# A change to a kernel

A Trainium2 kernel in raw Bass. Each change is traced through the code before it is run; then its result is given, and at the end why.

## The inputs

From the reference program:

~~~python
kernel_name = 'mk_xattn_ffn_d1_seqx_r4_0881f4'
~~~

The reference program's inputs, by name, type and shape:

~~~text
x: float32 [4, 512, 512]
ctx_512: float32 [4, 512, 128]
L0_xattn_Wq: float32 [128, 128]
L0_xattn_Wk: float32 [128, 128]
L0_xattn_gamma_raw: float32 []
L0_ffn_router_weight: float32 [16, 512]
L0_ffn_router_bias: float32 [16]
L0_ffn_gate_up_proj: float32 [16, 512, 1024]
L0_ffn_gate_up_proj_bias: float32 [16, 1024]
L0_ffn_down_proj: float32 [16, 512, 512]
L0_ffn_down_proj_bias: float32 [16, 512]
~~~

## The kernel

This version passes the check below. Parts that the changes do not touch are left out, as marked.

~~~python
import concourse.bass as bass
from concourse import mybir
from contextlib import ExitStack
P = 128
NB, N, H = 4, 512, 512
C = 128
HEADS = 4
E, TOP_K, D = 16, 4, 512
RT = N // P
NT = NB * RT
TOKENS = NB * N
HC = H // P
# ... lines 13 to 20 left out
AIM = KEEP - 4.5
BIG = 2.0 ** 100
UNROLL = 4
FROZEN = UNROLL
EARLY = NB - 1
TILES = -(-(TOKENS * TOP_K // P + E - 1 + FROZEN) // UNROLL) * UNROLL
SLOTS = E * TOKENS
GU = 2 * D
WIDE = GU + H
TABLE = TILES + 4
LAPS = TILES // UNROLL
SURE = TOKENS * TOP_K // P // UNROLL - 1
# ... lines 33 to 39 stand in the diff
DIRECT = FROZEN + 1
X_UNIT = 2.0 ** 11
def across_dma(T):
    return T - DIRECT + 1
def xattn_moe_kernel(nc, x, ctx_in, wq, wk, gamma_raw, rw, rb, gup, gupb, dwn, dwnb, out):
    f32r = mybir.dt.float32r
    fp32, u32, i32 = mybir.dt.float32, mybir.dt.uint32, mybir.dt.int32
    fp16 = mybir.dt.float16
    ALU = mybir.AluOpType
    ACT = mybir.ActivationFunctionType
    AX = mybir.AxisListType
    x_v = x.rearrange("b (r p) h -> p (b r) h", p=P)
# ... lines 52 to 56 left out
    slot_d = nc.dram_tensor("slot_rows", [SLOTS + P, 2], u32, kind="Internal").ap()
    ctx = ExitStack()
    with ctx:
        def sb(name, shape, dt=fp32):
            return ctx.enter_context(nc.sbuf_tensor(name, shape, dt))
        def sem(name):
            return ctx.enter_context(nc.semaphore(name))
# ... lines 64 to 72 left out
        ps_rw = ps_m[:, 128:128 + HC * E]
# ... lines 74 to 80 left out
        raw_w = sb("raw_w", [P, HC, WIDE])
        bgu = sb("bgu", [P, 3, GU])
        gslot = sb("gslot", [P, UNROLL, 2], u32)
# ... lines 84 to 90 left out
        half_bytes = 2 * HC * WIDE * 4
# ... lines 92 to 102 left out
        w = tile_sb("w", [P, 2, 2, HC, WIDE], f32r)
# ... lines 104 to 106 left out
        xh, xl = tile_sb("xh", [P, 2, H], f32r), tile_sb("xl", [P, 2, H], f32r)
# ... lines 108 to 129 left out
        rwT = sb("rwT", [P, HC * E])
# ... lines 131 to 159 left out
        pads = (SLOTS + P) // P
# ... lines 161 to 163 left out
        xn2 = sb("xn2", [P, RT, N])
# ... lines 165 to 173 left out
        ek = sb("ek", [P, RT, TOP_K])
        dl = sb("dl", [P, RT, TOP_K])
        ex = sb("ex", [P, RT, TOP_K])
        ex_n = sb("ex_n", [P, RT, TOP_K])
        den = sb("den", [P, RT])
        score = sb("score", [P, RT, TOP_K])
        hot = sb("hot", [P, RT, TOP_K, E])
        hotv = sb("hotv", [P, RT, TOP_K, E])
        onehot = sb("onehot", [P, RT, E])
        before = sb("before", [P, NT + 1, E])
        dense = sb("dense", [P, RT, E])
        dense_s = sb("dense_s", [P, RT, BD_ROWS])
# ... lines 186 to 203 stand in the diff
                     "a_done", "at_ps", "x1_done", "var1", "sd1", "aff1", "base_done", "var2", "sd2", "aff2",
                     "xn2_done", "xn2_out", "xt_ps", "xt_done", "logit_ps", "dl_done", "ex_done", "hot_done",
                     "rank_ps", "dense_done", "scT_ps", "scT_done", "bd_ps", "bo_done", "acc_out", "slots_done",
                     "payload_done", "scat", "chain", "words_done", "cnt_read", "table_in", "table_done", "guess_done", "counted", "moved", "ok_done", "ok_ps",
                     "raw_in0", "raw_in1", "hi_done", "lo_done", "xT_ps", "x16_high", "x16_low", "x16_across", "xh_done", "xl_done", "gu_ps", "gu_read", "gc_done", "sg_done",
                     "h_done", "hT_ps", "hh_done", "hl_done", "y_ps", "y_done", "added",
                     "gated", "all_added", "achain", "pchain", "turn"):
            S[name] = sem(name)
        x_in = [sem(f"x_in{b}") for b in range(NB)]
        gslot_in = [sem(f"gslot_in{k}") for k in range(UNROLL)]
        aslot_in = [sem(f"aslot_in{k}") for k in range(UNROLL)]
        gathered = [sem(f"gathered{k}") for k in range(UNROLL)]
        def known(T, below=1):
            return isinstance(T, int) and T < below
        def word(eng, row, T):
            if known(T, FROZEN) and row == 0:
                return 0
            cell = tile_tab[0:1, row, T:T + 1] if isinstance(T, int) else tile_tab[0:1, row, bass.ds(T, 1)]
            return eng.value_load(cell, min_val=0, max_val=(1 << 24) - 1)
        def field(eng, value, name):
            at_bit, bits, most = FIELDS[name]
            if isinstance(value, int):
                return (value >> at_bit) & ((1 << bits) - 1)
            return nc.s_assert_within(eng.snap((value >> at_bit) & ((1 << bits) - 1)), 0, most,
                                      skip_runtime_bounds_check_because="the table is built within these bounds")
        def final_lap(eng):
            return eng.value_load(laps_tab[0:1, 0:1], min_val=SURE, max_val=LAPS - 1)
        def direct(T):
            return known(T, DIRECT)
        def slot_count(T, k):
            return 16 * ((T - k) // UNROLL + 1) if isinstance(T, int) else 4 * (T - k) + 16
        block = ctx.enter_context(nc.Block())
        @block.sync
        def _(sp):
            sp.dma_start(wq_sb[:], wq).then_inc(S["const_in"], 16)
            sp.dma_start(wk_sb[:], wk).then_inc(S["const_in"], 16)
            sp.dma_start(ctx_sb[:, 0:RT, :], ctx_v[:, 0:RT, :]).then_inc(S["ctx_in_s"], 16)
            sp.dma_start(rw_sb[:], rw).then_inc(S["const_in"], 16)
            sp.dma_start(rb_sb[:], rb.rearrange("(a e) -> a e", a=1).broadcast_to([P, E])).then_inc(S["const_in"], 16)
            sp.dma_start(gam[:, 0:1], gamma_raw.rearrange("(a e) -> a e", a=1).broadcast_to([P, 1])).then_inc(S["const_in"], 16)
            sp.dma_start(ctx_sb[:, RT:NT, :], ctx_v[:, RT:NT, :]).then_inc(S["ctx_rest_in"], 16)
            for b in range(NB):
                sp.dma_start(x_sb[:, b * RT:(b + 1) * RT, :], x_v[:, b * RT:(b + 1) * RT, :]).then_inc(x_in[b], 16)
            sp.wait_ge(S["zeroed"], 2)
            for row in (0, 32, 64):
                sp.dma_start(bd_raw[row:row + E, :], dwnb).then_inc(S["bd_in"], 16)
            sp.wait_ge(S["dve_c"], 3)
            sp.dma_start(slot_d.rearrange("(p a) t -> p a t", p=P), pad_rows.bitcast(u32)).then_inc(S["pad_out"], 16)
            sp.dma_start(xn_d[TOKENS:TOKENS + P, :], zero_rows).then_inc(S["pad_out"], 16)
            sp.dma_start(xn_d[EARLY * N:TOKENS, :].rearrange("(r p) h -> p r h", p=P),
                         zero_rows.unsqueeze(1).broadcast_to([P, RT, H])).then_inc(S["pad_out"], 16)
            def load_half(e, h, bias_at, trio=0, j=0):
# ... lines 256 to 258 left out
                done, at = S[f"raw_in{h}"], RAW[h] * (e if isinstance(e, int) else j)
                for c in range(HALF * h, HALF * (h + 1)):
                    if c % HALF:
                        if not isinstance(e, int):
                            sp.wait_ge(done, 3 * RAW[h] * trio + at)
                        elif e:
                            sp.wait_ge(done, at)
                    sp.dma_start(raw_w[:, c, 0:GU], gate_up[:, c, :]).then_inc(done, 16)
                    sp.dma_start(raw_w[:, c, GU:WIDE], down[:, c, :]).then_inc(done, 16)
                    at += 32
                    if c == 0:
                        sp.dma_start(bgu[:, bias_at, :], bias.broadcast_to([P, GU])).then_inc(done, 16)
# ... lines 271 to 273 left out
            for b in range(NB):
                rows = slice(b * N, (b + 1) * N)
                if b == EARLY:
                    sp.wait_ge(S["scat"], 16 * RT * TOP_K * EARLY)
                    for k in range(FROZEN):
                        sp.dma_start(gslot[:, k, :], slot_d[k * P:(k + 1) * P, :]).then_inc(gslot_in[k], 16)
                        sp.dma_start(aslot[:, k, :], slot_d[k * P:(k + 1) * P, :]).then_inc(aslot_in[k], 16)
                sp.wait_ge(S["xn2_done"], RT * (b + 1))
                sp.dma_start(xn_d[rows, :].rearrange("(r p) h -> p r h", p=P), xn2[:]).then_inc(S["xn2_out"], 16)
                if b == EARLY:
                    sp.wait_ge(gathered[0], 16)
                    for h in range(2):
                        sp.wait_ge(S["lo_done"], HALF * (h + 1))
                        load_half(1, h, 1)
                sp.wait_ge(S["bo_done"], RT * (b + 1))
                sp.dma_start(out_v[rows, :].rearrange("(r p) h -> p r h", p=P), x_sb[:, b * RT:(b + 1) * RT, :]).then_inc(S["acc_out"], 16)
            sp.wait_ge(S["words_done"], 1)
            for row in range(2):
# ... lines 292 to 301 stand in the diff
                    sp.wait_ge(S["lo_done"], HC * (e - 1) + HALF * (h + 1))
                    load_half(e, h, e % 3)
            with sp.Fori(1, (E - 1) // 3) as trio:
                for j in range(1, 4):
                    for h in range(2):
                        sp.wait_ge(S["lo_done"], HC * 3 * trio + (HC * (j - 1) + HALF * (h + 1)))
                        load_half(3 * trio + j, h, j % 3, trio, j)
            sp.wait_ge(S["all_added"], 1)
        @block.gpsimd
        def _(pool):
            c = S["pool_c"]
            pool.memset(ident[:], 0.0).then_inc(c, 1)
            pool.memset(lower[:], 1.0).then_inc(c, 1)
            pool.memset(ones[:], 1.0).then_inc(c, 1)
            pool.wait_ge(c, 3)
            pool.affine_select(out=ident[:], in_=ident[:], compare_op=ALU.not_equal, fill=1.0, base=0,
                               pattern=[[-1, P]], channel_multiplier=1).then_inc(c, 1)
            pool.affine_select(out=lower[:], in_=lower[:], compare_op=ALU.is_gt, fill=0.0, base=0,
                               pattern=[[1, P]], channel_multiplier=-1).then_inc(c, 1)
            kw = dict(allow_small_or_imprecise_dtypes=True)
            pool.iota(iota_e[:], pattern=[[1, E]], base=0, channel_multiplier=0, **kw).then_inc(c, 1)
# ... lines 323 to 329 stand in the diff
            pool.memset(bd_raw[:], 0.0).then_inc(S["zeroed"], 1)
            pool.memset(dense_s[:], 0.0).then_inc(S["zeroed"], 1)
            n = [0]
            def link(ins):
                n[0] += 1
                ins.then_inc(S["pchain"], 1)
                pool.wait_ge(S["pchain"], n[0])
            scattered = [0]
            def scatter(batches, count):
                for k in range(scattered[0], min(scattered[0] + count, batches * RT * TOP_K)):
                    if k == 0:
# ... lines 341 to 352 left out
            for b in range(NB):
                for it, gain in enumerate(GAINS):
                    for h in range(2):
                        rr = slice(2 * h, 2 * h + 2)
                        pool.wait_ge(S["counted"], RT * (PASSES * b + it) + 2 * h + 2)
                        link(pool.tensor_scalar(step_u[:, h, 0:2], signs[:, b % 2, rr], float(N - 2 * AIM),
# ... lines 359 to 365 left out
            pool.wait_ge(S["xn2_out"], 16 * EARLY)
            pool.wait_ge(S["ctxT_ps"], NB)
            def gather(T, k):
                pool.wait_ge(gslot_in[k], slot_count(T, k))
                if not known(T, UNROLL):
                    if direct(T - UNROLL):
                        pool.wait_ge(S["xT_ps"], T - UNROLL + 1)
                    else:
                        pool.wait_ge(S["x16_low"], across_dma(T - UNROLL))
                pool.sem_inc(S["turn"], 1)
                pool.indirect_dma_start(xg[:, k, :], None, xn_d,
                                        bass.IndirectOffsetOnAxis(gslot[:, k, 0:1], 0)).then_inc(gathered[k], 16)
            def upper_x(T, k):
                pool.wait_ge(gathered[k], slot_count(T, k))
                if not direct(T - 2):
                    pool.wait_ge(S["x16_across"], 16 * across_dma(T - 2))
                pool.sem_inc(S["turn"], 1)
                pool.tensor_scalar(x16[:, k % 2, 0:H], xg[:, k, :], X_UNIT, None, ALU.mult).then_inc(S["x16_high"], 1)
            def add(T, k):
                pool.wait_ge(S["y_done"], T + 1)
                if not known(T):
                    pool.wait_ge(S["added"], 16 * T)
                pool.sem_inc(S["turn"], 1)
                pool.indirect_dma_start(out_v, bass.IndirectOffsetOnAxis(aslot[:, k, 0:1], 0),
# ... lines 390 to 397 stand in the diff
                gather(T, T)
# ... lines 399 to 408 stand in the diff
            for T in range(FROZEN, UNROLL * SURE):
                step(T, T % UNROLL)
            with pool.Fori(SURE, final + 1) as lap:
                for k in range(UNROLL):
                    step(UNROLL * lap + k, k)
# ... lines 414 to 424 stand in the diff
            n = [0]
            def link(ins):
                n[0] += 1
                ins.then_inc(S["achain"], 1)
                act.wait_ge(S["achain"], n[0])
            act.wait_ge(S["const_in"], 80)
            nc.scalar.activation(gam[:, 1:2], gam[:, 0:1], ACT.Sigmoid).then_inc(S["gam_done"], 1)
            def ctx_copy(b):
                act.wait_ge(S["ctxT_ps"], b + 1)
                if b:
                    act.wait_ge(S["k_ps"], b)
# ... lines 436 to 485 left out
            def norm(b):
                act.wait_ge(S["aff2"], b + 1)
                if b:
                    act.wait_ge(S["xn2_out"], 16 * b)
                for r in range(RT):
                    nc.scalar.activation(xn2[:, r, :], x_sb[:, RT * b + r, :], ACT.Identity,
# ... lines 492 to 501 left out
            def beside_search(b, it):
# ... lines 503 to 511 left out
                if b >= 2:
# ... lines 513 to 516 left out
                    if it == 5 and b + 1 < NB:
# ... lines 518 to 525 left out
            for b in range(NB):
                if b + 1 < NB:
# ... lines 528 to 532 left out
                if b + 2 < NB:
                    deviations(b + 2)
                if b + 1 < NB:
                    gates(b + 1)
                norm(b)
                if b == NB - 2:
                    exponentials(b)
                    for c in range(HC):
                        act.wait_ge(S[f"raw_in{c // HALF}"], RAW[c // HALF])
                        nc.scalar.copy(w[:, 0, 0, c, :], raw_w[:, c, :]).then_inc(S["hi_done"], 1)
                    routed(b)
            def load_slots(tile, k, buf, done):
                act.dma_start(buf[:, k, :], slot_d[bass.ds(tile * P, P), :]).then_inc(done[k], 16)
            def high_x(T, k):
                if direct(T):
                    act.wait_ge(S["xT_ps"], T + 1)
                else:
                    act.wait_ge(S["x16_across"], 16 * across_dma(T))
                if not known(T, 2):
                    act.wait_ge(S["gu_ps"], T - 1)
# ... lines 553 to 567 stand in the diff
                    act.wait_ge(S["y_ps"], T)
                nc.scalar.copy(hh[:, k % 2, :], ps_h[:]).then_inc(S["hh_done"], 1)
            def sigmoid(T, k):
                act.wait_ge(S["gc_done"], T + 1)
                if not known(T):
                    act.wait_ge(S["h_done"], T)
                nc.scalar.activation(sg[:], gc[:], ACT.Sigmoid, scale=ALPHA).then_inc(S["sg_done"], 1)
            def scale_y(T, k):
                act.wait_ge(aslot_in[k], slot_count(T, k))
                act.wait_ge(S["y_ps"], T + 2)
                if not known(T, 2):
                    act.wait_ge(S["added"], 16 * (T - 1))
                nc.scalar.mul(yb[:, k % 2, :], ps_y[k % 2][:],
                              aslot[:, k, 1:2].bitcast(fp32)).then_inc(S["y_done"], 1)
            def split_first(h):
                act.wait_ge(S[f"raw_in{h}"], 2 * RAW[h])
                act.wait_ge(S["acc_out"], 16 * NB)
                for c in range(HALF * h, HALF * (h + 1)):
                    nc.scalar.copy(w[:, 1, 0, c, :], raw_w[:, c, :]).then_inc(S["hi_done"], 1)
            def split_high(own, when):
                for h in range(2):
                    with act.If(field(act, own, f"{when}_{h}")):
                        buf = 1 - field(act, own, "buffer")
                        act.wait_ge(S[f"raw_in{h}"], RAW[h] * field(act, own, "expert") + 2 * RAW[h])
                        act.wait_ge(S["y_ps"], field(act, own, "start") + 1)
                        for c in range(HALF * h, HALF * (h + 1)):
                            nc.scalar.copy(w[:, bass.ds(buf, 1), 0, c, :].rearrange("p a d -> p (a d)"),
                                           raw_w[:, c, :]).then_inc(S["hi_done"], 1)
            def step(T, k):
# ... lines 597 to 610 stand in the diff
                if not known(T, FROZEN):
                    split_high(own, "late")
                elif T >= FROZEN - 2:
                    split_first(T - (FROZEN - 2))
                if not known(T, 3):
                    act.wait_ge(S["added"], 16 * (T - 2))
                if known(T, FROZEN) and T == FROZEN - 1:
                    act.wait_ge(S["table_in"], 32)
                    offs = word(act, 1, T)
                if not known(T, FROZEN - 1):
                    load_slots(field(act, offs, "slots_1"), (k + 1) % UNROLL, aslot, aslot_in)
            high_x(0, 0)
            exponentials(EARLY)
            routed(EARLY)
            for T in range(FROZEN):
                step(T, T)
            act.wait_ge(S["table_done"], 1)
            final = final_lap(act)
            for T in range(FROZEN, UNROLL * SURE):
                step(T, T % UNROLL)
            with act.Fori(SURE, final + 1) as lap:
                for k in range(UNROLL):
                    step(UNROLL * lap + k, k)
            high_h(UNROLL * final + (UNROLL - 1), UNROLL - 1)
            scale_y(UNROLL * final + (UNROLL - 1), UNROLL - 1)
        @block.tensor
        def _(pe):
# ... lines 638 to 642 left out
            for c in range(HC):
# ... lines 644 to 669 left out
            def router_products(b, r):
                pe.wait_ge(S["xt_done"], RT * b + r + 1)
                for c in range(HC):
                    last = nc.tensor.matmul(ps_logit[:, r * E:(r + 1) * E], xn2T[:, r, c * P:(c + 1) * P],
                                            rwT[:, c * E:(c + 1) * E], start=(c == 0), stop=(c == HC - 1))
# ... lines 675 to 694 left out
            def bias_rows(b):
                pe.wait_ge(S["scT_done"], b + 1)
                pe.wait_ge(S["s_done"], RT * min(b + 3, NB))
# ... lines 698 to 705 left out
            for c in range(HC):
                last = nc.tensor.matmul(ps_rw[:, 0:E], ones[:], rwT[:, c * E:(c + 1) * E], start=(c == 0), stop=(c == HC - 1))
# ... lines 708 to 712 left out
            for b in range(NB):
# ... lines 714 to 730 left out
                for r in range(RT):
# ... lines 732 to 735 left out
                    for c in range(HC):
# ... lines 737 to 744 left out
                if b + 1 < NB:
# ... lines 746 to 750 left out
            def tr_x(T, k):
                pe.wait_ge(gathered[k], slot_count(T, k))
                if not known(T):
                    pe.wait_ge(S["xl_done"], T)
                for c in range(HC):
                    last = T_(ps_x[:, c * P:(c + 1) * P], xg[:, k, c * P:(c + 1) * P], ident[:])
                last.then_inc(S["xT_ps"], 1)
            def tr_h(T, k):
                pe.wait_ge(S["h_done"], T + 1)
                if not known(T):
                    pe.wait_ge(S["hl_done"], T)
                for c in range(HC):
                    last = T_(ps_h[:, c * P:(c + 1) * P], hb[:, k % 2, c * P:(c + 1) * P], ident[:])
                last.then_inc(S["hT_ps"], 1)
            def product(out_ps, high, low, buf, cols):
                n_mm = 3 * HC
                m = 0
                for c in range(HC):
# ... lines 769 to 775 left out
            def gate_up(T, k, half, buf):
                cols = slice(half * 512, (half + 1) * 512)
                last = product(psG[k % 2][:, cols], xh[:, k % 2, :], xl[:, k % 2, :], buf, cols)
                if half:
                    last.then_inc(S["gu_ps"], 1)
            def down(T, k, buf):
                pe.wait_ge(S["hl_done"], T + 1)
                if not known(T, 2):
                    pe.wait_ge(S["y_done"], T - 1)
                product(ps_y[k % 2][:], hh[:, k % 2, :], hl[:, k % 2, :], buf, slice(GU, WIDE)).then_inc(S["y_ps"], 1)
            def step(T, k):
                own = word(pe, 0, T)
                buf, need = field(pe, own, "buffer"), HC * field(pe, own, "expert") + HC
                pe.wait_ge(S["lo_done"], need)
                if not direct(T):
                    pe.wait_ge(S["xh_done"], T + 1)
                pe.wait_ge(S["xl_done"], T + 1)
                if not known(T, 2):
                    pe.wait_ge(S["gu_read"], T - 1)
                gate_up(T, k, 0, buf)
                if known(T):
# ... lines 797 to 799 left out
                if direct(T + 1):
                    tr_x(T + 1, (k + 1) % UNROLL)
                if known(T):
                    bias_rows(EARLY)
                if known(T, 2) and T == 1:
                    pe.wait_ge(S["bo_done"], NT)
                gate_up(T, k, 1, buf)
                if not known(T):
                    down(T - 1, (k - 1) % UNROLL, field(pe, own, "buffer_before"))
            tr_x(0, 0)
            rank(EARLY)
            for T in range(FROZEN):
# ... lines 812 to 814 left out
            final = final_lap(pe)
            for T in range(FROZEN, UNROLL * SURE):
                step(T, T % UNROLL)
            with pe.Fori(SURE, final + 1) as lap:
                for k in range(UNROLL):
                    step(UNROLL * lap + k, k)
            last_tile = UNROLL * final + (UNROLL - 1)
            buf = field(pe, word(pe, 0, last_tile), "buffer")
# ... lines 823 to 825 left out
        def _(dve):
            n = [0]
            V = nc.vector
            def link(ins):
                n[0] += 1
                ins.then_inc(S["chain"], 1)
                dve.wait_ge(S["chain"], n[0])
# ... lines 833 to 847 left out
            V.tensor_copy(payload[:, :, 0].rearrange("p (i k) -> p i k", k=TOP_K),
                          token_id[:].bitcast(u32).unsqueeze(2).broadcast_to([P, NT, TOP_K])).then_inc(S["dve_c"], 1)
# ... lines 850 to 882 left out
            def thresholds(b):
# ... lines 884 to 895 left out
                link(V.tensor_scalar(above[:], above[:], 1.0 / BIG, float(KEEP - 1), ALU.mult, ALU.add))
                link(V.scalar_tensor_tensor(out=above[:], in0=tied[:], scalar=float(N), in1=above[:], op0=ALU.mult, op1=ALU.add))
                link(V.tensor_tensor(pick[:], iota8[:].unsqueeze(1).broadcast_to([P, RT, 8]),
                                     above[:].unsqueeze(2).broadcast_to([P, RT, 8]), ALU.is_equal))
# ... lines 900 to 903 left out
            def settle(b):
                dve.wait_ge(S["ok_ps"], b + 1)
                link(V.tensor_reduce(okf[:], ps_ok, AX.X, ALU.add))
                link(V.tensor_scalar(oki[:], okf[:], float(P * RT), None, ALU.is_lt))
# ... lines 908 to 916 left out
                            dve.drain()
                        V.max(top8[:, r, :], work[:, 0, :])
                        dve.drain()
                        V.tensor_copy(thr[:, r:r + 1], top8[:, r, (KEEP - 1) % 8:(KEEP - 1) % 8 + 1])
                        dve.drain()
            def add_bias(b, r):
                dve.wait_ge(S["xn2_done"], RT * b + r + 1)
                dve.wait_ge(S["bd_ps"], RT * b + r + 1)
                V.tensor_tensor(x_sb[:, RT * b + r, :], ps_bias[b][r], x_sb[:, RT * b + r, :], ALU.add).then_inc(S["bo_done"], 1)
            def low_x(T, k):
                if direct(T):
                    dve.wait_ge(S["xh_done"], T + 1)
                    V.tensor_tensor(xl[:, k % 2, :], ps_x[:], xh[:, k % 2, :].bitcast(fp32),
                                    ALU.subtract).then_inc(S["xl_done"], 1)
# ... lines 931 to 937 stand in the diff
                V.scalar_tensor_tensor(out=x16[:, k % 2, H:2 * H], in0=xg[:, k, :], scalar=X_UNIT,
                                       in1=x16[:, k % 2, 0:H], op0=ALU.mult, op1=ALU.subtract).then_inc(S["x16_low"], 1)
            def low_h(T, k):
                dve.wait_ge(S["hh_done"], T + 1)
                V.tensor_tensor(hl[:, k % 2, :], ps_h[:], hh[:, k % 2, :].bitcast(fp32),
                                ALU.subtract).then_inc(S["hl_done"], 1)
            def gate(T, k, bias):
                dve.wait_ge(S["gu_ps"], T + 1)
                V.tensor_tensor(gu[:], psG[k % 2][:], bgu[:, bass.ds(bias, 1), :].rearrange("p a d -> p (a d)"),
                                ALU.add).then_inc(S["gu_read"], 1)
                dve.wait_ge(S["gu_read"], T + 1)
                gv = gu[:].rearrange("p (d t) -> p t d", t=2)
                V.tensor_scalar(gc[:], gv[:, 0, :], LIMIT, None, ALU.min).then_inc(S["gc_done"], 1)
                V.tensor_scalar(uc[:], gv[:, 1, :], LIMIT, -LIMIT, ALU.min, ALU.max).then_inc(S["gated"], 1)
                dve.wait_ge(S["gated"], 2 * T + 1)
                dve.wait_ge(S["gc_done"], T + 1)
# ... lines 954 to 956 left out
                dve.wait_ge(S["sg_done"], T + 1)
                if not known(T, 2):
                    dve.wait_ge(S["hT_ps"], T - 1)
                V.tensor_tensor(hb[:, k % 2, :], h1[:], sg[:], ALU.mult).then_inc(S["h_done"], 1)
            def split_first(h):
                for c in range(HALF * h, HALF * (h + 1)):
                    dve.wait_ge(S["hi_done"], HC + c + 1)
                    V.tensor_tensor(w[:, 1, 1, c, :], raw_w[:, c, :], w[:, 1, 0, c, :].bitcast(fp32),
                                    ALU.subtract).then_inc(S["lo_done"], 1)
            def split_low(own):
                for h in range(2):
                    early, late = FIELDS[f"early_{h}"][0], FIELDS[f"late_{h}"][0]
                    with dve.If(dve.snap(((own >> early) & 1) + ((own >> late) & 1))):
                        buf = dve.snap(1 - field(dve, own, "buffer"), min_val=0, max_val=1)
                        need = HC * field(dve, own, "expert") + HC
                        for c in range(HALF * h, HALF * (h + 1)):
                            dve.wait_ge(S["hi_done"], need + (c + 1))
                            V.tensor_tensor(w[:, bass.ds(buf, 1), 1, c, :].rearrange("p a d -> p (a d)"), raw_w[:, c, :],
                                            w[:, bass.ds(buf, 1), 0, c, :].rearrange("p a d -> p (a d)").bitcast(fp32),
                                            ALU.subtract).then_inc(S["lo_done"], 1)
            def step(T, k):
                own = word(dve, 0, T)
# ... lines 979 to 986 stand in the diff
                elif T >= FROZEN - 2:
                    split_first(T - (FROZEN - 2))
            x_statistics(0)
            sim_statistics(0)
            first_guess(0)
            dve.wait_ge(S["ctxT_ps"], 2)
            V.tensor_copy(ctxT[:], ps_q[:]).then_inc(S["ctxT_done"], 1)
            dve.wait_ge(S["q_ps"], 2)
            V.tensor_copy(qT[:], ps_q[:]).then_inc(S["qk_done"], 1)
            dve.wait_ge(S["k_ps"], 2)
            V.tensor_copy(kT[:], ps_k[:]).then_inc(S["qk_done"], 1)
# ... lines 998 to 1007 left out
            for b in range(NB):
                dve.wait_ge(S["sig_done"], RT * (b + 1))
                for r in range(RT):
                    V.scalar_tensor_tensor(out=A[:, r, :], in0=sim[:, b % 2, r, :], scalar=thr[:, r:r + 1],
                                           in1=A[:, r, :], op0=ALU.is_ge, op1=ALU.mult).then_inc(S["a_done"], 1)
# ... lines 1013 to 1034 left out
                if b + 2 < NB:
                    x_statistics(b + 2)
                if b == EARLY:
                    for c in range(HC):
                        dve.wait_ge(S["hi_done"], c + 1)
                        V.tensor_tensor(w[:, 0, 1, c, :], raw_w[:, c, :], w[:, 0, 0, c, :].bitcast(fp32),
                                        ALU.subtract).then_inc(S["lo_done"], 1)
                if b + 2 < NB:
                    sim_statistics(b + 2)
                if b + 1 < NB:
                    thresholds(b + 1)
                if b + 2 < NB:
# ... lines 1047 to 1066 left out
                V.tensor_tensor(dl[:], best[:, :, 0:TOP_K], best[:, :, 0:1].broadcast_to([P, RT, TOP_K]),
# ... lines 1068 to 1070 left out
                link(V.tensor_tensor(hot[:].rearrange("p r k e -> p (r k) e"),
                                     iota_e[:].unsqueeze(1).broadcast_to([P, RT * TOP_K, E]),
                                     ek[:].rearrange("p r k -> p (r k)").unsqueeze(2).broadcast_to([P, RT * TOP_K, E]),
# ... lines 1074 to 1088 left out
                link(V.tensor_tensor(score[:], ex[:], den[:].unsqueeze(2).broadcast_to([P, RT, TOP_K]), ALU.mult))
                dve.wait_ge(S["rank_ps"], b + 1)
                link(V.tensor_tensor(pos[:], ps_rank.rearrange("p (r e) -> p r e", e=E),
                                     slot0_e[:].unsqueeze(1).broadcast_to([P, RT, E]), ALU.add))
                link(V.tensor_tensor(hotv[:], hot[:], pos[:].unsqueeze(2).broadcast_to([P, RT, TOP_K, E]), ALU.mult))
# ... lines 1094 to 1096 left out
                if b == EARLY - 1:
                    link(V.tensor_scalar(short[:], ps_cnt[:, 0:1], -1.0, float(FROZEN * P), ALU.mult, ALU.add))
                    link(V.tensor_scalar(short[:], short[:], 0.0, None, ALU.max))
                V.tensor_copy(payload[:, sl, 1].bitcast(fp32), score[:].rearrange("p r k -> p (r k)")).then_inc(S["payload_done"], 1)
                link(V.tensor_tensor(hotv[:].rearrange("p r k e -> p (r k) e"), hot[:].rearrange("p r k e -> p (r k) e"),
                                     score[:].rearrange("p r k -> p (r k)").unsqueeze(2).broadcast_to([P, RT * TOP_K, E]),
# ... lines 1103 to 1105 left out
                if b + 1 < NB:
# ... lines 1107 to 1109 left out
                V.tensor_copy(dense_s[:, :, 0:64].rearrange("p r (t e) -> p r t e", t=2)[:, :, :, 0:E].bitcast(f32r),
                              dense[:].unsqueeze(2).broadcast_to([P, RT, 2, E])).then_inc(S["dense_high"], 1)
                dve.wait_ge(S["dense_high"], b + 1)
                V.tensor_tensor(dense_s[:, :, 64:64 + E], dense[:], dense_s[:, :, 0:E], ALU.subtract).then_inc(S["dense_split"], 1)
                if b == EARLY - 1:
                    send(V.tensor_tensor(slot0_e[:, 0:1], slot0_e[:, 0:1], short[:], ALU.add))
                    link(V.tensor_tensor(fill[:, 0:1], fill[:, 0:1], short[:], ALU.add))
            dve.wait_ge(S["rank_ps"], NB)
            V.tensor_tensor(til_i[:], ps_cnt, fill[:], ALU.add).then_inc(S["cnt_read"], 1)
            dve.wait_ge(S["cnt_read"], 1)
            link(V.tensor_scalar(til_i[:], til_i[:], 7, None, ALU.arith_shift_right))
            link(V.tensor_scalar(til[:], til_i[:], 1.0, None, ALU.max))
            link(V.tensor_tensor_scan(cum[:], ones[:, 0:E], til[:], 0.0, ALU.mult, ALU.add))
            send(V.tensor_scalar(room[:], til[:], -1.0, float(TOKENS // P), ALU.mult, ALU.add))
# ... lines 1124 to 1136 stand in the diff
                link(V.tensor_tensor(held[:, 0:2, :], past[:, 0:2, :], turns[:], ALU.mult))
                send(V.tensor_reduce(flag[:, 0:1], held[:, 0:2, :], AX.XY, ALU.add))
                send(V.tensor_tensor(block_at[:], block_at[:], near[:], ALU.add))
                link(V.tensor_tensor(move[:], which[:, 1:5], which[:, 0:4], ALU.subtract))
                nth, splits, stays, second = flag[:, 1:2], flag[:, 2:3], flag[:, 3:4], flag[:, 4:5]
                last, last_1, last_2 = move[:, 1:2], move[:, 2:3], move[:, 3:4]
                send(V.scalar_tensor_tensor(out=nth, in0=which[:, 1:2], scalar=-float(TOKENS // P), in1=block_at[:, 1:2],
                                            op0=ALU.mult, op1=ALU.add))
                send(V.tensor_tensor(splits, last, last_1, ALU.max))
                link(V.tensor_scalar(stays, last, -1.0, 1.0, ALU.mult, ALU.add))
                send(V.scalar_tensor_tensor(out=splits, in0=splits, scalar=3.0, in1=last_2, op0=ALU.mult, op1=ALU.max))
                send(V.scalar_tensor_tensor(out=second, in0=last_1, scalar=1.0, in1=stays, op0=ALU.add, op1=ALU.mult))
                link(V.tensor_scalar(block_at[:], block_at[:], float(SLOTS // P), None, ALU.min))
# ... lines 1150 to 1156 stand in the diff
                link(V.scalar_tensor_tensor(out=splits, in0=which[:, 1:2], scalar=float(E - 1), in1=splits,
                                            op0=ALU.is_lt, op1=ALU.mult))
                V.scalar_tensor_tensor(out=words[:, 0:1], in0=splits, scalar=float(1 << FIELDS["early_0"][0]),
                                       in1=flag[:, 0:1], op0=ALU.mult, op1=ALU.add).then_inc(S["words_done"], 1)
                V.tensor_scalar(laps_tab[:], total_i[0:1, :], 2, None, ALU.arith_shift_right).then_inc(S["table_done"], 1)
            table_words()
            step(1, 1)
            step(2, 2)
            step(3, 3)
            dve.wait_ge(S["table_in"], 32)
            dve.wait_ge(S["table_done"], 1)
            final = final_lap(dve)
            for T in range(FROZEN, UNROLL * SURE):
                step(T, T % UNROLL)
            with dve.Fori(SURE, final + 1) as lap:
                for k in range(UNROLL):
                    step(UNROLL * lap + k, k)
            low_h(UNROLL * final + (UNROLL - 1), UNROLL - 1)
# ... lines 1175 to 1195 left out
~~~

## The check

Each version is built for the chip and then run in the instruction-level simulator with its race detector on. The run must end, and the outputs must be finite and agree with the reference within bounds. A version can fail by a data race, a semaphore race, a deadlock, NaN or inf, wrong values, a read of memory that it has not written, or a refusal by the build. The simulator fills memory that was never written with NaN and refuses most reads of bytes that still belong to an earlier tile. The race detector takes semaphore waits and drains, with what follows from them, as order. Queue order serves between TensorE's matmuls and transposes, except in the row-tile case below; on another engine it does not order a compute instruction's write after an earlier compute instruction's read, whatever the distance. It also counts as data races, when nothing orders them, two engines on one PSUM bank and 32-partition quadrant, reads included; two matmuls from different row tiles of one tiling mode into one bank and quadrant; and two Pool instructions in which different Q7 cores both read or both write the same 16 partitions, the cores being counted from each operand's start partition. A wait on an engine's compute instruction covers its earlier compute instructions. Most reads of SBUF or PSUM bytes last written under another tensor's name are refused, padding included.

## Change 1, to the kernel above

~~~diff
--- before.py
+++ after.py
@@ -33,7 +33,7 @@
 FIELDS = {"expert": (0, 4, E - 1), "buffer": (0, 1, 1), "early_0": (4, 1, 1), "early_1": (5, 1, 1),
           "late_0": (6, 1, 1), "late_1": (7, 1, 1), "start": (8, 7, TILES), "bias": (15, 2, 2),
           "buffer_before": (17, 1, 1),
-          "slots_1": (0, 9, SLOTS // P), "slots_4": (9, 9, SLOTS // P)}
+          "slots_1": (0, 9, SLOTS // P), "slots_5": (9, 9, SLOTS // P)}
 HALF = HC // 2
 BD_ROWS = 64 + E
 RAW = (32 * HALF + 16, 32 * HALF)
@@ -186,18 +186,18 @@
         denseT = sb("denseT", [BD_ROWS, RT * P], f32r)
         pos = sb("pos", [P, RT, E])
         posk = sb("posk", [P, RT, TOP_K])
-        near = sb("near", [P, 6])
+        near = sb("near", [P, 7])
         turns = sb("turns", [P, 2, E])
         til_i = sb("til_i", [P, E], i32)
         til, cum, room = sb("til", [P, E]), sb("cum", [P, E]), sb("room", [P, E])
         spare = hotv[:].rearrange("p r k e -> p (r k e)")
-        past, held = (spare[:, i * 6 * E:(i + 1) * 6 * E].rearrange("p (t e) -> p t e", e=E) for i in range(2))
-        which, block_at = sb("which", [P, 6]), sb("block_at", [P, 6])
+        past, held = (spare[:, i * 7 * E:(i + 1) * 7 * E].rearrange("p (t e) -> p t e", e=E) for i in range(2))
+        which, block_at = sb("which", [P, 7]), sb("block_at", [P, 7])
         move, flag = sb("move", [P, 4]), sb("flag", [P, 8])
         total_i = sb("total_i", [P, 1], i32)
         words = sb("words", [P, 2], i32)
         x16 = sb("x16", [P, 2, 2 * H], fp16)
-        xT16 = sb("xT16", [P, 2, 2 * HC, P], fp16)
+        xT16 = xn2[:].rearrange("p r n -> p (r n)").bitcast(fp16).rearrange("p (k c t) -> p k c t", k=UNROLL, t=P)
         S = {}
         for name in ("const_in", "ctx_in_s", "ctx_rest_in", "pad_out", "pool_c", "dve_c", "rsum_ps", "zeroed", "bd_in", "bd_high", "bd_split", "dense_high", "dense_split", "wT_ps", "wT_done", "gam_done",
                      "ctxT_ps", "ctxT_done", "q_ps", "k_ps", "qk_done", "s_ps", "s_done", "sig_done",
@@ -292,10 +292,10 @@
                 sp.dma_start(tile_tab[0:1, row, :], words[0:TABLE, row:row + 1]).then_inc(S["table_in"], 16)
             sp.wait_ge(S["table_in"], 32)
             sp.wait_ge(S["scat"], 16 * RT * TOP_K * NB)
-            for T in range(UNROLL):
-                k = T
-                sp.wait_ge(gathered[k], 16)
-                tile = field(sp, word(sp, 1, T), "slots_4")
+            for T in range(FROZEN, FROZEN + UNROLL + 1):
+                k = T % UNROLL
+                sp.wait_ge(gathered[k], 16 * (T // UNROLL))
+                tile = field(sp, word(sp, 1, T - 1), "slots_1") if T == FROZEN else field(sp, word(sp, 1, T - 5), "slots_5")
                 sp.dma_start(gslot[:, k, :], slot_d[bass.ds(tile * P, P), :]).then_inc(gslot_in[k], 16)
             for e in range(2, min(4, E)):
                 for h in range(2):
@@ -323,7 +323,7 @@
             pool.iota(slot0_e[:], pattern=[[TOKENS, E]], base=0, channel_multiplier=0, **kw).then_inc(c, 1)
             pool.iota(token_id[:], pattern=[[P, NT]], base=0, channel_multiplier=1).then_inc(c, 1)
             pool.iota(pad_i, pattern=[[1, (SLOTS + P) // P]], base=0, channel_multiplier=1).then_inc(c, 1)
-            pool.iota(near[:], pattern=[[1, 6]], base=-1, channel_multiplier=1, **kw).then_inc(c, 1)
+            pool.iota(near[:], pattern=[[1, 7]], base=-1, channel_multiplier=1, **kw).then_inc(c, 1)
             pool.memset(fill[:], float(P - 1)).then_inc(c, 1)
             pool.memset(turns[:], 0.0).then_inc(c, 1)
             pool.iota(iota8[:], pattern=[[1, 8]], base=0, channel_multiplier=0, **kw).then_inc(c, 1)
@@ -390,8 +390,8 @@
                                         yb[:, k % 2, :], None, bounds_check=TOKENS - 1, oob_is_err=False,
                                         compute_op=ALU.add).then_inc(S["added"], 16)
             def step(T, k):
-                gather(T + 3, (k + 3) % UNROLL)
-                upper_x(T + 2, (k + 2) % UNROLL)
+                gather(T + 4, k)
+                upper_x(T + 3, (k + 3) % UNROLL)
                 if not known(T):
                     add(T - 1, (k - 1) % UNROLL)
             for T in range(FROZEN):
@@ -399,10 +399,11 @@
             scatter(NB, NT * TOP_K)
             pool.wait_ge(S["xn2_out"], 16 * NB)
             pool.wait_ge(S["acc_out"], 16 * NB)
+            gather(FROZEN, 0)
             for T in range(1, FROZEN):
-                gather(T + 3, (T + 3) % UNROLL)
-                if not direct(T + 2):
-                    upper_x(T + 2, (T + 2) % UNROLL)
+                gather(T + 4, T)
+                if not direct(T + 3):
+                    upper_x(T + 3, (T + 3) % UNROLL)
                 add(T - 1, T - 1)
             pool.wait_ge(S["table_done"], 1)
             final = final_lap(pool)
@@ -414,11 +415,11 @@
             add(UNROLL * final + (UNROLL - 1), UNROLL - 1)
             pool.wait_ge(S["added"], 16 * UNROLL * final + 16 * UNROLL)
             pool.sem_inc(S["all_added"], 1)
-            for k in range(3):
+            for k in range(UNROLL):
                 pool.wait_ge(gathered[k], 16 * final + 32)
             pool.wait_ge(aslot_in[0], 16 * final + 32)
-            pool.wait_ge(gslot_in[3], 16 * final + 32)
-            pool.wait_ge(S["x16_across"], 64 * final + 16 * across_dma(UNROLL + 1))
+            pool.wait_ge(gslot_in[0], 16 * final + 48)
+            pool.wait_ge(S["x16_across"], 64 * final + 16 * across_dma(UNROLL + 2))
             pool.sem_inc(S["turn"], 1)
         @block.scalar
         def _(act):
@@ -553,15 +554,17 @@
                 if direct(T):
                     nc.scalar.copy(xh[:, k % 2, :], ps_x[:]).then_inc(S["xh_done"], 1)
                 else:
-                    nc.scalar.mul(xh[:, k % 2, :], xT16[:, k % 2, 0:HC, :].rearrange("p c t -> p (c t)"),
+                    nc.scalar.mul(xh[:, k % 2, :], xT16[:, k, 0:HC, :].rearrange("p c t -> p (c t)"),
                                   1.0 / X_UNIT).then_inc(S["xh_done"], 1)
             def turn_x(T, k):
                 act.wait_ge(S["x16_low"], across_dma(T))
-                if not direct(T - 2):
-                    act.wait_ge(S["xh_done"], T - 1)
-                    act.wait_ge(S["xl_done"], T - 1)
+                if known(T, DIRECT + 1):
+                    act.wait_ge(S["xn2_out"], 16 * NB)
+                if not direct(T - UNROLL):
+                    act.wait_ge(S["xh_done"], T - 3)
+                    act.wait_ge(S["xl_done"], T - 3)
                 act.sem_inc(S["turn"], 1)
-                act.dma_start_transpose(xT16[:, k % 2, :, :], x16[:, k % 2, :]).then_inc(S["x16_across"], 16)
+                act.dma_start_transpose(xT16[:, k, :, :], x16[:, k % 2, :]).then_inc(S["x16_across"], 16)
             def high_h(T, k):
                 act.wait_ge(S["hT_ps"], T + 1)
                 if not known(T, 2):
@@ -597,14 +600,14 @@
                 offs = 0
                 if not known(T, FROZEN):
                     own, offs = word(act, 0, T), word(act, 1, T)
-                    load_slots(field(act, offs, "slots_4"), k, gslot, gslot_in)
+                    load_slots(field(act, offs, "slots_5"), (k + 1) % UNROLL, gslot, gslot_in)
                 if not known(T):
                     high_h(T - 1, (k - 1) % UNROLL)
                 high_x(T + 1, (k + 1) % UNROLL)
                 if not known(T, FROZEN):
                     split_high(own, "early")
-                if not direct(T + 2):
-                    turn_x(T + 2, (k + 2) % UNROLL)
+                if not direct(T + 3):
+                    turn_x(T + 3, (k + 3) % UNROLL)
                 sigmoid(T, k)
                 if not known(T):
                     scale_y(T - 1, (k - 1) % UNROLL)
@@ -931,7 +934,7 @@
                 else:
                     dve.wait_ge(S["x16_across"], 16 * across_dma(T))
                     dve.wait_ge(S["gu_ps"], T - 1)
-                    V.tensor_scalar(xl[:, k % 2, :], xT16[:, k % 2, HC:2 * HC, :].rearrange("p c t -> p (c t)"),
+                    V.tensor_scalar(xl[:, k % 2, :], xT16[:, k, HC:2 * HC, :].rearrange("p c t -> p (c t)"),
                                     1.0 / X_UNIT, None, ALU.mult).then_inc(S["xl_done"], 1)
             def lower_x(T, k):
                 dve.wait_ge(S["x16_high"], across_dma(T))
@@ -979,8 +982,8 @@
                 if not known(T):
                     low_h(T - 1, (k - 1) % UNROLL)
                 low_x(T + 1, (k + 1) % UNROLL)
-                if not direct(T + 2):
-                    lower_x(T + 2, (k + 2) % UNROLL)
+                if not direct(T + 3):
+                    lower_x(T + 3, (k + 3) % UNROLL)
                 gate(T, k, field(dve, own, "bias"))
                 if not known(T, FROZEN):
                     split_low(own)
@@ -1124,13 +1127,13 @@
             send(V.scalar_tensor_tensor(out=turns[:, 1, :], in0=til[:], scalar=float(1 << FIELDS["start"][0]),
                                         in1=turns[:, 1, :], op0=ALU.mult, op1=ALU.add))
             send(V.tensor_scalar(total_i[:], cum[:, E - 1:E], -1.0, None, ALU.add))
-            link(V.tensor_tensor(past, near[:].unsqueeze(2).broadcast_to([P, 6, E]),
-                                 cum[:].unsqueeze(1).broadcast_to([P, 6, E]), ALU.is_ge))
+            link(V.tensor_tensor(past, near[:].unsqueeze(2).broadcast_to([P, 7, E]),
+                                 cum[:].unsqueeze(1).broadcast_to([P, 7, E]), ALU.is_ge))
             low_x(1, 1)
             for r in range(RT):
                 add_bias(EARLY, r)
             send(V.tensor_reduce(which[:], past, AX.X, ALU.add))
-            link(V.tensor_tensor(held, past, room[:].unsqueeze(1).broadcast_to([P, 6, E]), ALU.mult))
+            link(V.tensor_tensor(held, past, room[:].unsqueeze(1).broadcast_to([P, 7, E]), ALU.mult))
             send(V.tensor_reduce(block_at[:], held, AX.X, ALU.add))
             gate(0, 0, 0)
             def table_words():
@@ -1150,7 +1153,7 @@
                 send(V.scalar_tensor_tensor(out=splits, in0=nth, scalar=0.0, in1=splits, op0=ALU.is_equal, op1=ALU.mult))
                 send(V.scalar_tensor_tensor(out=second, in0=nth, scalar=1.0, in1=second, op0=ALU.is_equal, op1=ALU.mult))
                 send(V.scalar_tensor_tensor(out=stays, in0=nth, scalar=2.0, in1=stays, op0=ALU.is_equal, op1=ALU.mult))
-                link(V.scalar_tensor_tensor(out=words[:, 1:2], in0=block_at[:, 5:6], scalar=float(1 << FIELDS["slots_4"][0]),
+                link(V.scalar_tensor_tensor(out=words[:, 1:2], in0=block_at[:, 6:7], scalar=float(1 << FIELDS["slots_5"][0]),
                                             in1=block_at[:, 2:3], op0=ALU.mult, op1=ALU.add))
                 link(V.scalar_tensor_tensor(out=second, in0=stays, scalar=2.0, in1=second, op0=ALU.mult, op1=ALU.add))
                 link(V.scalar_tensor_tensor(out=splits, in0=splits, scalar=4.0, in1=second, op0=ALU.mult, op1=ALU.add))
~~~

### Trace

1. The diff, in order.
- `FIELDS`: `slots_4` becomes `slots_5`, 9 bits at bit 9.
- `near`, `which` and `block_at` grow to 7 columns; `past` and `held` become 7*E views of `hotv`.
- `xT16` becomes a four-slot fp16 view of `xn2`.
- SP loads `gslot` for tiles 4..8 instead of one per slot.
- The `near` iota has 7 columns.
- Pool gathers tile T+4 and runs `upper_x(T + 3)`. `gather(FROZEN, 0)` is added and the tail waits change.
- ACT: `high_x` and `turn_x` index `xT16` by k, `turn_x` has new waits and moves to T+3, and `load_slots` of `gslot` targets tile T+5.
- DVE: `low_x` indexes by k and `lower_x` moves to T+3.
- Table arithmetic uses 7 columns and `block_at[:, 6:7]`.

2. Table. `near` column j is T-1+j, so column 1 is T, column 2 is T+1 and column 6 is T+5, which match `slots_1` and `slots_5`. The clamp is SLOTS//P = 32768/128 = 256. The word is at most 256*512+256 = 131328, under `(1 << 24) - 1`. Block 256 ends at row 32896 = SLOTS+P, inside `slot_d`. `hotv` holds 4*4*16 = 256 elements per partition and the two views take 2*7*16 = 224. Closed.

3. SP's `gslot` loads. T=4 uses word 3 with `slots_1`, which is tile 4. T=5..8 use words 0..3 with `slots_5`, which are tiles 5..8. The waits are `16 * (T // UNROLL)`: 16 for T=4..7, and `gathered[0]` at 32 for T=8. That 32 needs `gather(4)`, which waits `gslot_in[0]` = 32 from SP's own first trip, then `xT_ps` 1. Before it Pool waits `acc_out` 64, which SP issued earlier. No cycle.

4. ACT's `gslot` loads. Step 4 loads tile 9 into slot 1, counting 16 (tile 1), 32 (SP, tile 5), 48. Could it overwrite offsets that `gather(5)` still reads? `turn_x(5)` in ACT step 2 waited `x16_low` 1, which follows `upper_x(5)`, which waited `gathered[1]` 32. In general, tile T+1's `turn_x` ran in step T-2, before step T's load. Closed, and the same chain keeps `gslot_in` increments of a slot apart.

5. Gather into `xg`. `gather(8)` replaces tile 4 and waits `xT_ps` 5, because tile 4 is direct. `gather(9)` replaces tile 5 and waits `x16_low` >= `across_dma(5)` = 1, which covers both readers: `lower_x(5)` itself waited `x16_high` 1. Closed.

6. `xT16` over `xn2`. 4*512 fp32 are 4096 fp16, and 4*8*128 = 4096, so the shape fits, under the same tensor's name. The first transpose, tile 5, waits `xn2_out` 64, so the store of the last batch has read the bytes. No other reader of `xn2` is printed; some bodies are left out. For slot reuse, tile 9 waits `xh_done` and `xl_done` >= 6, the sixth copies, tile 5's. Closed on the printed lines.

7. Start-up cycle check. Pool at T=2: `gather(6)` needs `xT_ps` 3 (`tr_x(2)`, PE step 1), then `upper_x(5)`, then `add(1)`. ACT step 2 issues `turn_x(5)` before `scale_y(1)`, and `upper_x(5)` precedes `add(1)`. At T=3: `gather(7)` needs `xT_ps` 4 (PE step 2), then `upper_x(6)`, then `add(2)`; ACT step 3 has `turn_x(6)` before `scale_y(2)`. `tr_x(4)` needs `gathered[0]` 32, issued early. No deadlock is visible.

8. Tail. The last tile is L = 4*final+3. `gather(L+4)` brings each `gathered[k]` to 16*final+32. ACT's last `gslot` load is tile L+5 in slot 0, count 16*final+48. The last transpose is tile 4*final+6, count 16*(4*final+2) = 64*final+32, the same as `across_dma(UNROLL + 2)` gives. All match.

9. The semaphore `x16_across`. Every transpose does `.then_inc(S["x16_across"], 16)` on one semaphore, and readers wait at intermediate counts: `high_x` and `low_x` at `16 * across_dma(T)`, `upper_x` at `16 * across_dma(T - 2)`. Can two transposes now be in flight together?

Before the change, step T issued `turn_x(T + 2)` after `high_x(T + 1)`, which had waited the count of tile T+1, the transpose immediately before. At most one was outstanding.

After it, step T still runs `high_x(T + 1)` but then issues `turn_x(T + 3)`. The transpose immediately before is tile T+2, issued in step T-1.

10. Search for another order between tile T+2's completion and tile T+3's issue. `turn_x(T + 3)` waits `x16_low` for T+3. `lower_x(T + 3)` follows `low_x(T + 1)`, which waits tile T+1. `upper_x(T + 3)` waits `across_dma(T + 1)`, again T+1. The changed `xh_done` and `xl_done` waits concern tile T-1. `load_slots` and `high_h` wait on neither transpose. Nothing covers T+2.

First trips: `turn_x(5)` issues in ACT step 2. `turn_x(6)` issues in step 3, after `high_x(4)`, which is direct and waits only `xT_ps`; `upper_x(6)` has no `x16_across` wait because tile 4 is direct. Transposes 5 and 6 are therefore both outstanding, with no wait between them.

Middle trip, step 8: `high_x(9)` waits 16*5 = 80. `turn_x(11)` issues with tile 10 possibly outstanding.

11. Consequence. The waits for 16, in `high_x(5)`, `low_x(5)` and `upper_x(7)`, can be met by increments of tile 6's transpose mixed with tile 5's. Does queue order exclude this? The Trainium skill's DMA page says completion is not FIFO per issuing engine, and that two DMAs in flight sharing one semaphore let a wait pass before the earlier has landed, so one semaphore is needed per in-flight slot. `gathered`, `gslot_in` and `aslot_in` are per slot; `x16_across` remains single although `xT16` now has four slots. Both transposes are on ACT, so the crossbar's two-stream corruption does not apply. The suspicion stands.

12. Forecast. Tables, slot counts, aliasing and start-up order close. The open fault is the shared `x16_across`, reached from tiles 5 and 6 on every run: a wait that different increments can meet. It also leaves reads of `xT16` and rewrites of `x16` unproven, which could be reported as a data race, but the semaphore is the root. Some doubt remains over whether the detector takes one queue's transposes as ordered.

Verdict before the run: it fails with a semaphore race (chance of passing: 24 in 100).

### Result

The version failed with a semaphore race.

~~~text
SemaphoreRace: Pool (I-1026) waits for semaphore $169 x16_across >= 16, which can be met by Activation (I-2435) (incremented it to 16) and also by Activation (I-2454) (incremented it to 32): on hardware the wait may pass after either.
~~~

## Trying a fix

Steps 9 to 11 of the trace already found this fault. The two Activation instructions, I-2435 and I-2454, fit the transposes of tiles 5 and 6. Pool's wait for 16 on x16_across, I-1026, is then `upper_x(7)`. A repair has to separate transposes that can be in flight together; two parity semaphores suffice and keep the earlier issue.

~~~diff
--- before.py
+++ after.py
@@ -206,9 +206,12 @@
                      "rank_ps", "dense_done", "scT_ps", "scT_done", "bd_ps", "bo_done", "acc_out", "slots_done",
                      "payload_done", "scat", "chain", "words_done", "cnt_read", "table_in", "table_done", "guess_done", "counted", "moved", "ok_done", "ok_ps",
-                     "raw_in0", "raw_in1", "hi_done", "lo_done", "xT_ps", "x16_high", "x16_low", "x16_across", "xh_done", "xl_done", "gu_ps", "gu_read", "gc_done", "sg_done",
+                     "raw_in0", "raw_in1", "hi_done", "lo_done", "xT_ps", "x16_high", "x16_low", "xh_done", "xl_done", "gu_ps", "gu_read", "gc_done", "sg_done",
                      "h_done", "hT_ps", "hh_done", "hl_done", "y_ps", "y_done", "added",
                      "gated", "all_added", "achain", "pchain", "turn"):
             S[name] = sem(name)
         x_in = [sem(f"x_in{b}") for b in range(NB)]
+        x16_across = [sem(f"x16_across{j}") for j in range(2)]
+        def across_count(T, k):
+            return 8 * (across_dma(T) + k % 2)
         gslot_in = [sem(f"gslot_in{k}") for k in range(UNROLL)]
         aslot_in = [sem(f"aslot_in{k}") for k in range(UNROLL)]
@@ -379,5 +382,5 @@
                 pool.wait_ge(gathered[k], slot_count(T, k))
                 if not direct(T - 2):
-                    pool.wait_ge(S["x16_across"], 16 * across_dma(T - 2))
+                    pool.wait_ge(x16_across[k % 2], across_count(T - 2, k))
                 pool.sem_inc(S["turn"], 1)
                 pool.tensor_scalar(x16[:, k % 2, 0:H], xg[:, k, :], X_UNIT, None, ALU.mult).then_inc(S["x16_high"], 1)
@@ -420,5 +423,6 @@
             pool.wait_ge(aslot_in[0], 16 * final + 32)
             pool.wait_ge(gslot_in[0], 16 * final + 48)
-            pool.wait_ge(S["x16_across"], 64 * final + 16 * across_dma(UNROLL + 2))
+            for j in range(2):
+                pool.wait_ge(x16_across[j], 32 * final + 16)
             pool.sem_inc(S["turn"], 1)
         @block.scalar
@@ -549,5 +553,5 @@
                     act.wait_ge(S["xT_ps"], T + 1)
                 else:
-                    act.wait_ge(S["x16_across"], 16 * across_dma(T))
+                    act.wait_ge(x16_across[k % 2], across_count(T, k))
                 if not known(T, 2):
                     act.wait_ge(S["gu_ps"], T - 1)
@@ -565,5 +569,5 @@
                     act.wait_ge(S["xl_done"], T - 3)
                 act.sem_inc(S["turn"], 1)
-                act.dma_start_transpose(xT16[:, k, :, :], x16[:, k % 2, :]).then_inc(S["x16_across"], 16)
+                act.dma_start_transpose(xT16[:, k, :, :], x16[:, k % 2, :]).then_inc(x16_across[k % 2], 16)
             def high_h(T, k):
                 act.wait_ge(S["hT_ps"], T + 1)
@@ -933,5 +937,5 @@
                                     ALU.subtract).then_inc(S["xl_done"], 1)
                 else:
-                    dve.wait_ge(S["x16_across"], 16 * across_dma(T))
+                    dve.wait_ge(x16_across[k % 2], across_count(T, k))
                     dve.wait_ge(S["gu_ps"], T - 1)
                     V.tensor_scalar(xl[:, k % 2, :], xT16[:, k, HC:2 * HC, :].rearrange("p c t -> p (c t)"),
~~~

Tiles 5 and 6 now reach 16 on separate semaphores, and tiles 7 and 8 reach 32. `turn_x(T + 3)` follows the wait of `high_x(T + 1)` on its own parity, so its increment comes after the counted ones. Both tail counts are 32*final+16, for tiles 4*final+5 and 4*final+6. One semaphore more is used. The remaining risk is a hidden data race around `xT16` over `xn2`, or an omitted use of `x16_across`. Chance of passing: 84 in 100.

The patched version passed the check.

The run confirms that two semaphores, one per parity, are enough for the check, although the transposes of neighbouring tiles may still be in flight together; the patched version was not run on a chip. The patch cures the fault: each parity has at most one transpose outstanding, because `high_x(T + 1)` waits its full count before `turn_x(T + 3)`. No wait was added before that issue, so neither the earlier issue nor the four slots of `xT16` are given up.

## Why change 1 failed

The rule, from the DMA page of the Trainium skill, is that with two DMAs in flight on one semaphore, a wait for the first one's count can pass before the first has landed. Before the change, `high_x(T + 1)` waited for the immediately preceding transpose before `turn_x(T + 2)` was issued, so the single semaphore was enough.

A chip could be harmed (not run): the page reports stale reads when in-flight DMAs share a semaphore. `upper_x(7)` could overwrite `x16` under tile 5's transpose, and `high_x(5)` could read unfinished `xT16`.

The trace in hindsight. The forecast before the first run was right. Steps 9 to 11 decided it, and they hold in what they conclude.

One detail of step 10 is false: `high_x(4)` does not wait only `xT_ps`, because `if not known(T, 2)` also makes it wait `gu_ps` >= 3. That count is tile 2's product and does not cover tile 5's transpose, so the conclusion stands.

The result settles step 12's doubt for the semaphore: the checker does not take the increments of two transposes on ACT's queue, with no wait between them, as ordered. Step 6 could not see the left-out bodies; the patched version keeps that view and passes the check. The data race mentioned in step 12 would follow from the same semaphore, and the check reports none in the patched version.

To carry over. When a DMA is issued a stage earlier, check that a wait for the previous DMA's full count still precedes it; if two can now be in flight, a single semaphore with intermediate waits no longer identifies which one landed.
